# A change to a kernel

A Trainium2 kernel in Tile for eight cores. Each change is traced through the code before it is run; then its result is given, and at the end why.

## The inputs

From the reference program:

~~~python
kernel_name = 'mk_recurrent_d1_jaxref_r4_c70a21'
~~~

The reference program's inputs, by name, type and shape, before any split over the cores:

~~~text
L0_attn_x: bfloat16 [4, 1024, 256]
L0_attn_W_q: bfloat16 [256, 256]
L0_attn_W_k: bfloat16 [256, 256]
L0_attn_W_v: bfloat16 [256, 256]
L0_attn_W_o: bfloat16 [256, 256]
L0_ffn_wqkv: bfloat16 [2, 256, 1536]
L0_ffn_q_scale: bfloat16 [2, 64]
L0_ffn_k_scale: bfloat16 [2, 64]
L0_ffn_wo: bfloat16 [2, 512, 256]
L0_ffn_ln_g: bfloat16 [2, 256]
L0_ffn_ln_b: bfloat16 [2, 256]
L0_ffn_w1: bfloat16 [2, 256, 1364]
L0_ffn_b1: bfloat16 [2, 1364]
L0_ffn_w2: bfloat16 [2, 682, 256]
L0_ffn_b2: bfloat16 [2, 256]
~~~

## The kernel

This version passes the check below.

~~~python
import contextlib
import itertools
import ml_dtypes
import numpy as np
from concourse import bass, mybir
from concourse.kernels.custom_comms.operand import DstId, remote_transfer
from concourse.kernels.custom_comms.subchip_allgather import plan
from concourse.libnrt import TRN2_NUM_CORES_PER_NODE, PhysicalAddress, get_dma_mask_from_physical, logical_to_physical_core_id
BF = mybir.dt.bfloat16
F32 = mybir.dt.float32
AF = mybir.ActivationFunctionType
ALU = mybir.AluOpType
ENG = mybir.EngineType
GROUPS = [list(range(8))]
HID = 682
LN_EPS = 1e-5
DH = 64
FILLS = [[0, 2, 2, 1, 1, 1, 3, 4, 4, 2, 2, 3], [1, 2, 1, 1, 1, 1, 2, 2, 2, 1, 1, 1]]
T = [slice(256, 512), slice(0, 256)]
ORDER = (2, 3, 0, 1)
SEGS = [[(1, 0, 2, 0), (3, 2, 2, 256)], [(0, 0, 1, 0), (2, 1, 2, 128), (4, 3, 1, 384)]]
def input_shard_spec():
    return {
        "L0_attn_x": (("core_a", "core_b"), None, None),
        "L0_attn_W_q": ("hbm", None),
        "L0_attn_W_k": ("hbm", None),
        "L0_attn_W_v": ("hbm", None),
    }
def _tables():
    half = np.arange(0, DH, 2, dtype=np.float64)
    inv = 1.0 / 10000.0 ** (half / DH)
    t = np.arange(-128, 512, dtype=np.float64)
    fr = t[:, None] * inv[None, :]
    base = (half + 0.4 * DH) / (1.4 * DH)
    sc = base[None, :] ** ((t[:, None] - 192.0) / 64.0)
    cos, sin = np.cos(fr), np.sin(fr)
    cols = [(cos * sc).T[:, 128:], (sin * sc).T[:, 128:], (cos / sc).T, (sin / sc).T]
    return np.concatenate(cols, 1).astype(ml_dtypes.bfloat16)
def _consts():
    out = np.zeros((128, 512), np.float32)
    p = np.arange(128)
    out[:, 0:128] = np.eye(128)
    out[:, 128:256] = np.eye(128) - 1.0 / 256.0
    out[:, 256:384] = np.where(p[None, :] > p[:, None], -1e30, 0.0)
    out[:, 384:512] = p[:, None] // 32 == p[None, :] // 32
    return out.astype(ml_dtypes.bfloat16)
PIECES = [(0, slice(0, 512)), (1, slice(0, 256)), (1, slice(256, 512))]
def gather(tc, every, fin, halves):
    NODE = TRN2_NUM_CORES_PER_NODE
    same = plan(2, 0) == plan(2, 1)
    with tc.collective(replica_groups=GROUPS, shared_outs=[every[:]], sems=3, alternate_barrier_sems=True) as cc:
        for i in halves:
            for arm in tc.SwitchCoreId([ENG.Pool], n=NODE if same else 4 * NODE):
                node = arm.node_id_4 & 1
                first = arm.logical % NODE // 8 * 8
                cores = [logical_to_physical_core_id(first + r, node, trn_type="TRN2") for r in range(8)]
                me = arm.logical % 8
                pa = PhysicalAddress.from_phys(cores[0])
                masks = [get_dma_mask_from_physical(c, cores[0]) for c in cores]
                for n, (half, cols) in enumerate(PIECES):
                    if half == i:
                        cc.remote_dma_fused([remote_transfer(dst_ids=[DstId(rid=pa.rid, pnc=pa.pnc)], dma_engine_mask=masks[me], remote_sem=cc.sems[n].sem, src=fin[:, i, cols], dst=every[:, i, me, cols])])
                for n, (half, cols) in enumerate(PIECES):
                    if half == i and me == 0:
                        cc.wait_inc(cc.sems[n], sum(m.bit_count() for m in masks), acquire=[every[:, half, :, cols]])
def chunk(c):
    return (c * 128, 128 if c < 5 else 42)
def kernel(tc, ins, outs):
    nc = tc.nc
    sel_np = np.zeros((8, 128, 2), np.float32)
    sel_np[1::2, :, 0] = 1.0
    consts = (nc.inline_tensor(sel_np.reshape(8 * 128, 2), name="sel_tab"), nc.inline_tensor(_tables(), name="rot_tab"), nc.inline_tensor(_consts(), name="cst_tab"))
    pids = (nc.vector.partition_id(), nc.sync.partition_id())
    with tc.tile_pool(name="chk", bufs=1) as chk:
        unsafe = program(tc, ins, outs, consts, pids, chk)
        with tc.If(unsafe != 0):
            program(tc, ins, outs, consts, pids, None)
def program(tc, ins, outs, consts, pids, chk):
    nc = tc.nc
    out = outs[0]
    x = ins["L0_attn_x"]
    mmul = nc.tensor.matmul
    sel_d, tab_d, cst_d = consts
    pid_v, pid_s = pids
    exact = chk is None
    if not exact:
        rcs = chk.tile([128, 128], F32, name="rcs")
        rok = chk.tile([128, 128], F32, name="rok")
        cnt = chk.tile([128, 1], F32, name="cnt")
        cntb = chk.tile([128, 1], BF, name="cntb")
        cnts = chk.tile([128, 8, 1], BF, name="cnts")
        bad = chk.tile([1, 8], F32, name="bad")
        badi = chk.tile([1, 1], mybir.dt.int32, name="badi")
    with contextlib.ExitStack() as ctx:
        E = ctx.enter_context
        cst = E(tc.tile_pool(name="cst", bufs=1))
        wk = E(tc.tile_pool(name="wk", bufs=2))
        psS = E(tc.psum_pool(name="psS", bufs=3))
        psA = E(tc.psum_pool(name="psA", bufs=1))
        psM = E(tc.psum_pool(name="psM", bufs=1))
        E(tc.manual_schedule(engines={ENG.Activation, ENG.DVE, ENG.PE, ENG.Pool}))
        def mm():
            return psM.tile([128, 512], F32, name="mm", tag="mm")
        def mmb():
            return psM.tile([128, 1024], BF, name="mmb", tag="mm")
        def S2():
            return psS.tile([128, 2, 512], F32, name="S2", tag="S2")
        def S2b():
            return psS.tile([128, 2, 1024], BF, name="S2b", tag="S2")
        def rsqrt(dst, src, bias):
            nc.scalar.activation(dst, src, AF.Ln, bias=bias)
            nc.scalar.activation(dst, dst, AF.Exp, scale=-0.5)
        nc.scalar.preload_act_table_set("natural_log_exp_and_others")
        wsrc = cst.tile([128, 512], BF, name="wsrc")
        nc.gpsimd.memset(wsrc[:], 0.5)
        def pre(p, n):
            for _ in range(n):
                mmul(p, wsrc[:, 0:128], wsrc[:], start=True, stop=True)
        hv = pid_v % 2
        half = cst.tile([128, 1], BF, name="half")
        nc.vector.tensor_copy(half[:], wsrc[:, bass.ds(hv * 256, 1)])
        epsc = cst.tile([128, 1], F32, name="epsc")
        nc.gpsimd.memset(epsc[:], LN_EPS)
        tiny = cst.tile([128, 1], F32, name="tiny")
        nc.gpsimd.memset(tiny[:], 1e-30)
        xs = cst.tile([128, 8, 256], BF, name="xs")
        xv = x.rearrange("b (n p) d -> p (b n) d", p=128)
        for i in range(4):
            (nc.sync if i % 2 == 0 else nc.scalar).dma_start(out=xs[:, 2 * i : 2 * i + 2, :], in_=xv[:, 2 * i : 2 * i + 2, :])
        cons = cst.tile([128, 512], BF, name="cons")
        nc.sync.dma_start(out=cons[:], in_=cst_d[:, :])
        ident, cen, negM, heads = cons[:, 0:128], cons[:, 128:256], cons[:, 256:384], cons[:, 384:512]
        wA = {}
        for n in ("q", "k", "v"):
            wA[n] = cst.tile([128, 256], BF, name="wA" + n)
            nc.scalar.dma_start(out=wA[n][:], in_=ins["L0_attn_W_" + n][:, :])
        wrot = [cst.tile([128, 2, 2, 2, 8, 32], BF, name=f"wrot{l}", tag="wrot") for l in range(2)]
        wqkv = [cst.tile([128, 2, 1536], BF, name=f"wqkv{l}", tag="wqkv") for l in range(2)]
        wo = [cst.tile([128, 4, 256], BF, name=f"wo{l}") for l in range(2)]
        w1 = [cst.tile([128, 2, 2 * HID], BF, name=f"w1{l}") for l in range(2)]
        w2 = [cst.tile([128, 6, 256], BF, name=f"w2{l}") for l in range(2)]
        rowt = cst.tile([33, 4 * 256 + 2 * HID], BF, name="rowt")
        rows = [rowt[0:1, :], rowt[32:33, :]]
        qks = [cst.tile([128, 128], BF, name=f"qks{l}") for l in range(2)]
        tab = cst.tile([128, 2304], BF, name="tab")
        tabq = [cst.tile([128, 2, 2, 512], BF, name=f"tabq{l}", tag="tabq") for l in range(2)]
        tabk = [cst.tile([128, 2, 2, 640], BF, name=f"tabk{l}", tag="tabk") for l in range(2)]
        woA = cst.tile([128, 2, 256], BF, name="woA")
        sel = cst.tile([128, 2], F32, name="sel")
        def load_qkv(l, eng):
            eng.dma_start(out=qks[l][:, 0:64], in_=ins["L0_ffn_q_scale"][l : l + 1, :].to_broadcast([128, 64]))
            eng.dma_start(out=qks[l][:, 64:128], in_=ins["L0_ffn_k_scale"][l : l + 1, :].to_broadcast([128, 64]))
            eng.dma_start(out=wqkv[l][:], in_=ins["L0_ffn_wqkv"][l].rearrange("(k p) n -> p k n", p=128))
            for i in range(4) if l == 0 else ():
                eng.dma_start(out=tab[32 * i : 32 * i + 32, :], in_=tab_d[:, :])
        def load_rest(l, eng):
            eng.dma_start(out=wo[l][:], in_=ins["L0_ffn_wo"][l].rearrange("(k p) n -> p k n", p=128))
            eng.dma_start(out=rows[l][:, 0:256], in_=ins["L0_ffn_ln_g"][l : l + 1, :])
            eng.dma_start(out=rows[l][:, 256:512], in_=ins["L0_ffn_ln_b"][l : l + 1, :])
            eng.dma_start(out=rows[l][:, 512:768], in_=ins["L0_ffn_b2"][l : l + 1, :])
            eng.dma_start(out=rows[l][:, 1024 : 1024 + 2 * HID], in_=ins["L0_ffn_b1"][l : l + 1, :])
            eng.dma_start(out=w1[l][:], in_=ins["L0_ffn_w1"][l].rearrange("(k p) n -> p k n", p=128))
            eng.dma_start(out=w2[l][:, 0:5, :], in_=ins["L0_ffn_w2"][l, 0:640].rearrange("(k p) n -> p k n", p=128))
            eng.dma_start(out=w2[l][0:42, 5, :], in_=ins["L0_ffn_w2"][l, 640:682])
        load_qkv(0, nc.sync)
        nc.sync.dma_start(out=sel[:], in_=sel_d[bass.ds(pid_s * 128, 128), :])
        load_rest(0, nc.sync)
        nc.sync.dma_start(out=woA[:], in_=ins["L0_attn_W_o"].rearrange("(k p) n -> p k n", p=128))
        load_rest(1, nc.sync)
        load_qkv(1, nc.sync)
        WT = {n: cst.tile([128, 2, 2, 4, 32], BF, name="WT" + n) for n in ("q", "k")}
        for n in ("q", "k"):
            nc.gpsimd.memset(WT[n][:], 0.0)
        xnT = cst.tile([128, 2, 129 + 1024], BF, name="xnT")
        nc.gpsimd.memset(xnT[:, :, 0:129], 0.0)
        VA = cst.tile([128, 8, 8, 17], BF, name="VA")
        nc.gpsimd.memset(VA[:, :, :, 16:17], 1.0)
        ones = cst.tile([128, 64], BF, name="ones")
        nc.gpsimd.memset(ones[:], 1.0)
        zrow = cst.tile([33, 128], BF, name="zrow")
        nc.gpsimd.memset(zrow[:], 0.0)
        inv256 = cst.tile([128, 128], BF, name="inv256")
        nc.gpsimd.memset(inv256[:], 1.0 / 256.0)
        ncen = cst.tile([128, 128], BF, name="ncen")
        nc.gpsimd.memset(ncen[:], -1.0 / 256.0)
        WTv = cst.tile([128, 2, 128], BF, name="WTv")
        QT = cst.tile([128, 2, 1024], BF, name="QT")
        KT = cst.tile([128, 2, 1024], BF, name="KT")
        KM = cst.tile([128, 4, 2, 1024], BF, name="KM", tag="KM")
        for i in range(2):
            nc.gpsimd.memset(KM[:].bitcast(F32)[:, :, :, 256 * i : 256 * i + 256], 0.0)
        woT = cst.tile([128, 3, 256], BF, name="woT")
        oA = cst.tile([128, 8, 2, 4, 16], BF, name="oA")
        oP = cst.tile([128, 512], BF, name="oP")
        def k_apart(half):
            for j in range(4):
                r, t = slice(32 * j, 32 * j + 32), slice(512 * half, 512 * half + 512)
                nc.gpsimd.tensor_copy(KM[r, j, :, t], KT[r, :, t])
        def a_prep():
            pt = S2b()
            for i, n in enumerate(("k", "q", "v")):
                for k in range(2):
                    nc.tensor.transpose(pt[:, 0, 256 * i + 128 * k : 256 * i + 128 * k + 128], wA[n][:, 128 * k : 128 * k + 128], ident)
            for i, n in enumerate(("k", "q", "v")):
                for k in range(2):
                    v = pt[:, 0, 256 * i + 128 * k : 256 * i + 128 * k + 128]
                    if n == "v":
                        nc.scalar.copy(out=WTv[:, k, :], in_=v)
                    else:
                        nc.scalar.copy(out=WT[n][:, k, :, :, 0:16], in_=v.rearrange("p (g h d) -> p g h d", g=2, h=4))
        def a_qkv():
            for n, dst in (("k", KT), ("q", QT)):
                S = S2()
                for g in range(2):
                    for k in range(2):
                        mmul(S[:, g, :], WT[n][:, k, g].rearrange("p a b -> p (a b)"), xnT[:, k, 129:641], start=(k == 0), stop=(k == 1))
                nc.scalar.copy(out=dst[:, :, 0:512], in_=S[:])
                if n == "k":
                    k_apart(0)
                yield
            p = mm()
            for b in range(4):
                for k in range(2):
                    mmul(p[:, 128 * b : 128 * b + 128], xnT[:, k, 129 + 128 * b : 257 + 128 * b], WTv[:, k, :], start=(k == 0), stop=(k == 1))
            nc.scalar.copy(out=VA[:, 0:4, :, 0:16], in_=p[:].rearrange("p (n h d) -> p n h d", n=4, h=8))
            yield
        def a_qkv1():
            tok = slice(641, 1153)
            for n, dst in (("k", KT), ("q", QT)):
                S = S2()
                for g in range(2):
                    for k in range(2):
                        mmul(S[:, g, :], WT[n][:, k, g].rearrange("p a b -> p (a b)"), xnT[:, k, tok], start=(k == 0), stop=(k == 1))
                nc.scalar.copy(out=dst[:, :, 512:1024], in_=S[:])
                if n == "k":
                    k_apart(1)
                yield
            p = S2()[:, 0, :]
            for b in range(4):
                for k in range(2):
                    mmul(p[:, 128 * b : 128 * b + 128], xnT[:, k, 641 + 128 * b : 769 + 128 * b], WTv[:, k, :], start=(k == 0), stop=(k == 1))
            nc.scalar.copy(out=VA[:, 4:8, :, 0:16], in_=p.rearrange("p (n h d) -> p n h d", n=4, h=8))
        def a_units(depth):
            pend = []
            def group(qh, g):
                acc, nk = [], 4 * qh + 4
                def pv(kb, hp, P):
                    if not acc:
                        acc.append(psA.tile([128, 4, 4, 17], F32, name="acc", tag="acc"))
                    for j in range(2):
                        jj = 2 * hp + j
                        for q in range(max(0, kb - 4 * qh), 4):
                            mmul(acc[0][:, q, jj, :], P[:, j, 128 * q : 128 * q + 128], VA[:, kb, 4 * g + jj, :], start=(kb == 0 and jj == 0 and q == 0), stop=(kb == nk - 1 and jj == 3 and q == 3))
                    if (kb, hp) == (nk - 1, 1):
                        u0 = 64 + 32 * qh + 16 * g
                        rc = wk.tile([128, 16], F32, name="rcA") if exact else rcs[:, u0 : u0 + 16]
                        rc = rc[:, 0:16].rearrange("p (a b) -> p a b", a=4)
                        nc.vector.reciprocal(rc.unsqueeze(3), acc[0][:, :, :, 16:17])
                        nc.vector.tensor_tensor(oA[:, 4 * qh : 4 * qh + 4, g], acc[0][:, :, :, 0:16], rc.unsqueeze(3).to_broadcast([128, 4, 4, 16]), op=ALU.mult)
                return pv
            for qh in range(2):
                for g in range(2):
                    nk = 4 * qh + 4
                    pv = group(qh, g)
                    if exact:
                        nmA = wk.tile([128, 4, 4], BF, name="nmA")
                        for q in range(4):
                            n = 128 * (4 * qh + q + 1)
                            for jj in range(4):
                                r = slice(32 * jj, 32 * jj + 32)
                                S = S2()
                                lhs = QT[r, g, 512 * qh + 128 * q : 512 * qh + 128 * q + 128]
                                for b in range((n + 511) // 512):
                                    w = min(512, n - 512 * b)
                                    last = n <= 512 * b + 512
                                    mmul(S[:, b, 0:w], lhs, KT[r, g, 512 * b : 512 * b + w], start=True, stop=not last)
                                    if last:
                                        mmul(S[:, b, w - 128 : w], ident, negM, start=False, stop=True)
                                mx = wk.tile([128, 1], F32, name="mx")
                                nc.vector.tensor_reduce(mx[:], S[:].rearrange("p a b -> p (a b)")[:, 0:n], axis=mybir.AxisListType.X, op=ALU.max)
                                nc.vector.tensor_scalar(nmA[:, q, jj : jj + 1], mx[:], -1.0, None, op0=ALU.mult)
                    for kb in range(nk):
                        q0 = max(0, (kb - 4 * qh) * 128)
                        for hp in range(2):
                            S = S2()
                            for j in range(2):
                                jj = 2 * hp + j
                                mmul(S[:, j, q0:512], KM[:, jj, g, 128 * kb : 128 * kb + 128], QT[:, g, 512 * qh + q0 : 512 * qh + 512], start=True, stop=not exact)
                                for q in range(q0 // 128, 4) if exact else ():
                                    mmul(S[:, j, 128 * q : 128 * q + 128], nmA[:, q, jj : jj + 1].to_broadcast([128, 128]), ident, start=False, stop=(q == 3))
                            P = wk.tile([128, 2, 512], BF, name="PA", bufs=depth + 2)
                            nc.scalar.activation(P[:, :, q0:512], S[:, :, q0:512], AF.Exp, scale=0.25)
                            if kb >= 4 * qh:
                                v = P[:, :, q0 : q0 + 128]
                                nc.gpsimd.affine_select(v, v, pattern=[[0, 2], [1, 128]], base=0, channel_multiplier=-1, compare_op=ALU.is_ge, fill=0.0)
                            pend.append((pv, kb, hp, P))
                            if len(pend) > depth:
                                f, *a = pend.pop(0)
                                f(*a)
                            yield
            for f, *a in pend:
                f(*a)
        mv8 = cst.tile([128, 8, 2], F32, name="mv8")
        nm8 = cst.tile([128, 8], F32, name="nm8")
        rs8 = cst.tile([128, 8], F32, name="rs8")
        xn8 = cst.tile([128, 8, 256], BF, name="xn8", tag="h")
        def ln_stats(i):
            st = wk.tile([128, 6], F32, name="st")
            nc.vector.bn_stats(st[:], xs[:, i, :])
            nc.vector.bn_aggr(mv8[:, i, :], st[:])
        def ln_rs(g):
            rs = rs8[:, 4 * g : 4 * g + 4]
            rsqrt(rs, mv8[:, 4 * g : 4 * g + 4, 1], epsc[:])
            nc.vector.scalar_tensor_tensor(nm8[:, 4 * g : 4 * g + 4], mv8[:, 4 * g : 4 * g + 4, 0], -1.0, rs, op0=ALU.mult, op1=ALU.mult)
        def ln_xn(i, act):
            if act:
                nc.scalar.activation(xn8[:, i, :], xs[:, i, :], AF.Identity, scale=rs8[:, i : i + 1], bias=nm8[:, i : i + 1])
            else:
                nc.vector.tensor_scalar(xn8[:, i, :], xs[:, i, :], mv8[:, i, 0:1], rs8[:, i : i + 1], op0=ALU.subtract, op1=ALU.mult)
        def ln_tr(g, act, n):
            pt = S2b()
            for i in range(4 * g, 4 * g + 4):
                for k in range(2):
                    c = 512 * k + 128 * (i - 4 * g)
                    nc.tensor.transpose(pt[:, 0, c : c + 128], xn8[:, i, k * 128 : k * 128 + 128], ident)
            o, v = xnT[:, :, 129 + g * 512 : 641 + g * 512], pt[:, 0, :].rearrange("p (k t) -> p k t", k=2)
            if act:
                nc.scalar.copy(out=o, in_=v)
            else:
                nc.vector.tensor_copy(o, v)
            pre(S2()[:, 0, :], n)
        qc = [cst.tile([128, 4], F32, name=f"qc{l}") for l in range(2)]
        gb = [cst.tile([128, 6], F32, name=f"gb{l}") for l in range(2)]
        b1c = [cst.tile([128, 12], F32, name=f"b1c{l}") for l in range(2)]
        def prep_rot(l):
            wv = wqkv[l][:, :, 0:1024].rearrange("p k (i h s d) -> p k i h s d", i=2, h=8, s=2)
            for r in range(2):
                for k in range(2):
                    nc.gpsimd.tensor_copy(wrot[l][:, k, :, r], wv[:, k, :, :, r])
        def prep_scales(l):
            pc = mm()
            for i in range(4):
                for j in range(4):
                    mmul(pc[32 * j : 32 * j + 32, i : i + 1], qks[l][0:1, 32 * i : 32 * i + 32], ones[0:1, 0:1], start=True, stop=True, tile_position=(0, 32 * j))
            nc.vector.tensor_copy(qc[l][:], pc[:, 0:4])
        def prep_tab(l):
            for i, t in enumerate((tabq[l], tabk[l])):
                n = 512 + 128 * i
                for cs in range(2):
                    for r in range(2):
                        nc.vector.tensor_scalar(t[:, cs, r, :], tab[:, 1024 * i + n * cs : 1024 * i + n * cs + n], qc[l][:, 2 * i + r : 2 * i + r + 1], None, op0=ALU.mult)
                    yield
        def prep_ffn(l):
            o1 = ones[32 * l : 32 * l + 1, 0:1]
            S = mm()
            pc, pb = S[:, 0:6], S[:, 16:28]
            for j in range(3):
                for k in range(2):
                    mmul(pc[:, 2 * j + k : 2 * j + k + 1], rows[l][:, 256 * j + 128 * k : 256 * j + 128 * k + 128], o1, start=True, stop=True)
            nc.vector.tensor_copy(gb[l][:], pc[:, 0:6])
            lnb = wk.tile([128, 2], BF, name="lnb")
            nc.vector.tensor_copy(lnb[:], pc[:, 2:4])
            yield
            mmul(pb[:, 0:12], zrow[32 * l : 32 * l + 1, :], zrow[32 * l : 32 * l + 1, 0:12], start=True, stop=False)
            cols = [(part, c, *chunk(c)) for part in range(2) for c in range(6)]
            for part, c, s, w in cols:
                mmul(pb[0:w, 6 * part + c : 6 * part + c + 1], rows[l][:, 1024 + part * HID + s : 1024 + part * HID + s + w], o1, start=False, stop=False)
            for part, c, s, w in sorted(cols, key=lambda a: a[3]):
                for k in range(2):
                    mmul(pb[0:w, 6 * part + c : 6 * part + c + 1], w1[l][:, k, part * HID + s : part * HID + s + w], lnb[:, k : k + 1], start=False, stop=(part == 1 and c == 4 and k == 1))
            nc.vector.tensor_copy(b1c[l][:], pb[:, 0:12])
        def pair_exchange(recv, send):
            NODE = TRN2_NUM_CORES_PER_NODE
            same = plan(2, 0) == plan(2, 1)
            with tc.collective(replica_groups=GROUPS, shared_outs=[recv], sems=1, alternate_barrier_sems=True) as cc:
                for arm in tc.SwitchCoreId([ENG.Pool], n=NODE if same else 4 * NODE):
                    me = arm.logical % NODE
                    peer = logical_to_physical_core_id(me ^ 1, arm.node_id_4 & 1, trn_type="TRN2")
                    mask = get_dma_mask_from_physical(arm.pa.phys, peer)
                    pa = PhysicalAddress.from_phys(peer)
                    cc.remote_dma_fused([remote_transfer(dst_ids=[DstId(rid=pa.rid, pnc=pa.pnc)], dma_engine_mask=mask, remote_sem=cc.sems[0].sem, src=send(me % 2), dst=recv)])
                cc.wait_inc(cc.sems[0], 16, acquire=[recv])
        class Unit:
            def __init__(self, l, xin, qkT, i, G, n_pre=0):
                self.l, self.i = l, i
                self.own = own = G < 2
                self.n = n = 512 if own else 256
                self.q = qkT[:, i, G, :, 128:640] if own else qkT[:, 1, :, :, 0:128]
                self.tt = wk.tile([128, 2, 2, 512], BF, name="tt", bufs=2)
                self.sq = wk.tile([128, 2, 512], BF, name="sq", bufs=2)
                self.sb = wk.tile([128, 2, 512], BF, name="sb", bufs=3)
                self.S = S2()
                pre(self.S[:, 0, :], n_pre)
                for g, k in ((G, 0), (G, 1)) if own else ((0, 0), (0, 1), (1, 0), (1, 1)):
                    for r in range(2):
                        o = self.S[:, r, :] if own else self.S[:, r, 128 * g : 128 * g + 128]
                        w = wrot[l][:, k, i, r, 4 * g : 4 * g + 4].rearrange("p h d -> p (h d)")
                        mmul(o, w, xin[:, k, 129 - k : 641 - k] if own else xin[:, k, 1 - k : 129 - k], start=(k == 0), stop=(k == 1))
            def copy(self):
                nc.scalar.copy(out=self.sb[:, :, 0 : self.n], in_=self.S[:, :, 0 : self.n])
            def squares(self):
                b = self.sb[:, :, 0 : self.n]
                nc.vector.tensor_tensor(self.sq[:, :, 0 : self.n], b, b, op=ALU.mult)
            def products(self):
                if self.own:
                    t = tabk[self.l][:, :, :, 128:640] if self.i else tabq[self.l][:]
                    nc.vector.tensor_tensor(self.tt[:], self.sb[:].unsqueeze(1).to_broadcast([128, 2, 2, 512]), t, op=ALU.mult)
                    return
                b = self.sb[:, :, 0:256].rearrange("p r (c t) -> p r c t", c=2)
                for cs in range(2):
                    o = self.tt[:, cs, :, 0:256].rearrange("p r (c t) -> p r c t", c=2)
                    nc.vector.tensor_tensor(o, b, tabk[self.l][:, cs, :, 0:128].unsqueeze(2).to_broadcast([128, 2, 2, 128]), op=ALU.mult)
            def adds(self, eng):
                v = lambda cs, r: self.tt[:, cs, r, 0 : self.n] if self.own else self.tt[:, cs, r, 0 : self.n].rearrange("p (c t) -> p c t", c=2)
                o = lambda r: self.q[:, r] if self.own else self.q[:, :, r]
                eng.tensor_tensor(o(0), v(0, 0), v(1, 1), op=ALU.subtract)
                eng.tensor_tensor(o(1), v(0, 1), v(1, 0), op=ALU.add)
            def sums(self):
                self.ps = mm()
                for r in range(2):
                    mmul(self.ps[:, 0 : self.n], heads, self.sq[:, r, 0 : self.n], start=(r == 0), stop=(r == 1))
            def inv(self):
                self.ri = wk.tile([128, 512], F32, name="ri", bufs=3)
                ln = wk.tile([128, 512], F32, name="lnr", bufs=1)
                nc.scalar.activation(ln[:, 0 : self.n], self.ps[:, 0 : self.n], AF.Ln, bias=tiny[:])
                nc.scalar.activation(self.ri[:, 0 : self.n], ln[:, 0 : self.n], AF.Exp, scale=-0.5)
            def scale(self):
                w = self.n if self.own else 128
                for g in range(self.n // w):
                    q = self.q if self.own else self.q[:, g]
                    ri = self.ri[:, w * g : w * g + w].unsqueeze(1).to_broadcast([128, 2, w])
                    nc.vector.scalar_tensor_tensor(q, ri, 1e12, q, op0=ALU.min, op1=ALU.mult)
        def b_v(l, xin, vt, b, n, copy, n_pre=0):
            S = S2()
            pre(S[:, 0, :], n_pre)
            for i in range(n):
                c0 = (b + i) * 128 + 1
                for k in range(2):
                    mmul(S[:, i, :], xin[:, k, c0 - k : c0 - k + 128], wqkv[l][:, k, 1024:1536], start=(k == 0), stop=(k == 1))
            copy(vt[:, b : b + n, :, 0:64], S[:, 0:n].rearrange("p n (a b) -> p n a b", a=8))
        if exact:
            nmB = cst.tile([128, 8, 5, 1], BF, name="nmB")
            hal = cst.tile([128, 1], BF, name="hal")
            nc.vector.tensor_scalar(hal[:], sel[:, 0:1], 1.0, 1e30, op0=ALU.subtract, op1=ALU.mult)
        def b_max(qkT, G):
            for j in range(4):
                p = slice(32 * j, 32 * j + 32)
                S = S2()
                for w in range(4):
                    o = S[:, w // 2, 256 * (w % 2) : 256 * (w % 2) + 256]
                    for r in range(2):
                        mmul(o, qkT[p, 0, G, r, 128 + 128 * w : 256 + 128 * w], qkT[p, 1, G, r, 128 * w : 128 * w + 256], start=(r == 0 and w % 2 == 0), stop=False, tile_position=(32 * j, 0))
                    if w == 0:
                        mmul(o[:, 0:128], ident, hal[:].to_broadcast([128, 128]), start=False, stop=False)
                    mmul(o[:, 0:128], negM, ident, start=False, stop=False)
                    mmul(o[:, 128:256], ident, negM, start=False, stop=(w % 2 == 1))
                mx = wk.tile([128, 4], F32, name="mxB")
                nc.vector.tensor_reduce(mx[:].rearrange("p (a b) -> p a b", a=2), S[:].rearrange("p a (b c) -> p a b c", b=2), axis=mybir.AxisListType.X, op=ALU.max)
                nc.vector.tensor_scalar(nmB[:, 4 * G + j, 0:4, 0], mx[:], -1.0, None, op0=ALU.mult)
                nc.vector.tensor_tensor(nmB[:, 4 * G + j, 4], nmB[:, 4 * G + j, 0], hal[:], op=ALU.add)
        def b_score(qkT, G, t, n):
            if exact and t == 0:
                b_max(qkT, G)
            S = [S2(), S2()]
            pre(S[0][:, 0, :], n)
            for kb, w, n, c in SEGS[t]:
                for r in range(2):
                    for j in range(4):
                        p = slice(32 * j, 32 * j + 32)
                        mmul(S[j // 2][:, j % 2, c : c + 128 * n], qkT[p, 1, G, r, kb * 128 : kb * 128 + 128], qkT[p, 0, G, r, 128 + w * 128 : 128 + (w + n) * 128], start=(c == 0 and r == 0), stop=False, tile_position=(32 * j, 0))
            Ps = []
            for a in range(2):
                for j in range(2):
                    for i in range(4) if exact else ():
                        m = nmB[:, 4 * G + 2 * a + j, 4 if t == 1 and i == 0 else i]
                        mmul(S[a][:, j, 128 * i : 128 * i + 128], m.to_broadcast([128, 128]), ident, start=False, stop=False)
                    mmul(S[a][:, j, :].rearrange("p (a b) -> p a b", a=4)[:, t::2, :], negM, ident.unsqueeze(1).to_broadcast([128, 2, 128]), start=False, stop=True)
                P = wk.tile([128, 2, 4, 128], BF, name="P", bufs=6)
                nc.scalar.activation(P[:].rearrange("p a b c -> p a (b c)"), S[a][:], AF.Exp, scale=8.0)
                v = P[:, :, 1 - t :: 2, :]
                nc.gpsimd.affine_select(v, v, pattern=[[0, 2], [0, 2], [-1, 128]], base=0, channel_multiplier=1, compare_op=ALU.is_ge, fill=0.0)
                Ps.append(P)
            return Ps
        def b_pv(l, vt, hp, Ps):
            oN = wk.tile([128, 4, 2, 64], BF, name="oN", bufs=3)
            num = S2()
            for j in range(2):
                nv = num[:, j, 0:260].rearrange("p (w d) -> p w d", w=4)
                for t in range(2):
                    for kb, w, n, c in SEGS[t]:
                        for i in range(n):
                            mmul(nv[:, w + i, :], Ps[t][:, j, c // 128 + i, :], vt[:, kb, 2 * hp + j, :], start=(t == 0 and c + i == 0), stop=(t == 1 and c + 128 * i == 384))
            nv = num[:, :, 0:260].rearrange("p j (w d) -> p j w d", w=4)
            u0 = 32 * l + 8 * hp
            rc = wk.tile([128, 8], F32, name="rc") if exact else rcs[:, u0 : u0 + 8]
            rc = rc[:, 0:8].rearrange("p (a b) -> p a b", a=2)
            nc.vector.reciprocal(rc.unsqueeze(3), nv[:, :, :, 64:65])
            nc.vector.tensor_tensor(oN[:].rearrange("p w j d -> p j w d"), nv[:, :, :, 0:64], rc.unsqueeze(3).to_broadcast([128, 2, 4, 64]), op=ALU.mult)
            return oN
        def b_tr(oT, hp, oN):
            pt = mmb()
            for w in range(4):
                nc.tensor.transpose(pt[:, 128 * w : 128 * w + 128], oN[:, w].rearrange("p a b -> p (a b)"), ident)
            nc.vector.tensor_copy(oT[:, hp, :], pt[:, 0:512])
        def b_layer(l, xin, x1, qkT, vt, oT, fills, side):
            nc.gpsimd.tensor_copy(vt[:, 1:5, :, 64:65], ones[:, 0:32].rearrange("p (a b c) -> p a b c", a=4, b=8))
            nc.gpsimd.tensor_copy(vt[:, 0, :, 64:65], sel[:, 0:1].unsqueeze(1).to_broadcast([128, 8, 1]))
            U = lambda i, G, n=0: Unit(l, xin, qkT, i, G, n)
            Ps, oN = {}, {}
            def score(G, t, k):
                for a, P in enumerate(b_score(qkT, G, t, k)):
                    Ps.setdefault(2 * G + a, []).append(P)
            def work(u, eng=None):
                u.products()
                u.adds(eng or nc.vector)
            def step():
                fill(next(fills))
            q0 = U(0, 0)
            q0.copy()
            q0.squares()
            step()
            k0 = U(1, 0)
            k0.copy()
            next(side, None)
            q0.sums()
            work(q0)
            q0.inv()
            k0.squares()
            h = U(1, 2)
            next(side, None)
            k0.sums()
            work(k0)
            h.copy()
            k0.inv()
            q0.scale()
            h.squares()
            step()
            q1 = U(0, 1)
            next(side, None)
            h.sums()
            work(h)
            q1.copy()
            h.inv()
            k0.scale()
            q1.squares()
            step()
            next(side, None)
            k1 = U(1, 1)
            q1.sums()
            work(q1)
            h.scale()
            k1.copy()
            q1.inv()
            k1.squares()
            score(0, 0, 0)
            b_v(l, xin, vt, 1, 2, nc.scalar.copy)
            next(side, None)
            k1.sums()
            work(k1)
            q1.scale()
            k1.inv()
            step()
            k1.scale()
            next(side, None)
            step()
            b_v(l, xin, vt, 3, 2, nc.vector.tensor_copy)
            score(0, 1, 0)
            step()
            b_v(l, xin, vt, 0, 1, nc.scalar.copy)
            step()
            score(1, 0, 0)
            fill(1)
            oN[0] = b_pv(l, vt, 0, Ps[0])
            step()
            score(1, 1, 0)
            fill(1)
            oN[1] = b_pv(l, vt, 1, Ps[1])
            b_tr(oT, 0, oN[0])
            step()
            if l == 0:
                prep_scales(1)
                for _ in prep_tab(1):
                    pass
            b_tr(oT, 1, oN[1])
            step()
            oN[2] = b_pv(l, vt, 2, Ps[2])
            step()
            oN[3] = b_pv(l, vt, 3, Ps[3])
            b_tr(oT, 2, oN[2])
            step()
            S = S2()
            for hp in range(4):
                if hp == 2:
                    b_tr(oT, 3, oN[3])
                for dc in (1, 0):
                    mmul(S[:, dc, :], wo[l][:, hp, dc * 128 : dc * 128 + 128], oT[:, hp, :], start=(hp == 0), stop=(hp == 3))
            for a, n in ((255, 257), (0, 255)):
                for dc in (1, 0):
                    nc.vector.tensor_tensor(x1[:, dc, 1 + a : 1 + a + n], S[:, dc, a : a + n], xin[:, dc, 129 + a : 129 + a + n], op=ALU.add)
        def edge(x1, ev):
            pair_exchange(ev[:], lambda h: x1[:, 1, 511:513])
            nc.vector.tensor_scalar(x1[:, 1, 0:1], ev[:, 1:2], sel[:, 0:1], None, op0=ALU.mult)
        def b_ln(l, x1, side):
            prep = prep_ffn(l)
            h = cst.tile([128, 2, 512], BF, name="h", tag="h")
            X = [S2(), S2()]
            sq = wk.tile([128, 2, 512], BF, name="lsq", tag="sq", bufs=2)
            rstd = wk.tile([128, 512], F32, name="rstd", tag="lnr", bufs=1)
            for i, t in enumerate(T):
                for c in range(2):
                    for k in range(2):
                        mmul(X[i][:, 0, 256 * c : 256 * c + 256], cen if k == c else ncen[:], x1[:, k, 1 - k + t.start : 1 - k + t.stop], start=(k == 0), stop=(k == 1))
            for i in range(2):
                nc.scalar.activation(sq[:, i], X[i][:, 0, :], AF.Square)
            next(side, None)
            next(prep)
            for i in range(2):
                for c in range(2):
                    mmul(X[i][:, 1, 0:256], inv256[:], sq[:, i, 256 * c : 256 * c + 256], start=(c == 0), stop=(c == 1))
            for i, t in enumerate(T):
                rsqrt(rstd[:, t], X[i][:, 1, 0:256], epsc[:])
            nc.scalar.preload_act_table_set("gelu_and_others")
            next(side, None)
            for i, t in enumerate(T):
                for c in range(2):
                    nc.vector.scalar_tensor_tensor(h[:, c, t], X[i][:, 0, 256 * c : 256 * c + 256], gb[l][:, c : c + 1], rstd[:, t], op0=ALU.mult, op1=ALU.mult)
            next(prep, None)
            next(side, None)
            return h
        def b_ffn(l, h, down, between):
            hid = cst.tile([128, 6, 512], BF, name="hid", tag="hid")
            placed = []
            for n in range(6):
                i, c0 = n // 3, 2 * (n % 3)
                S = S2()
                for j in range(2):
                    s, w = chunk(c0 + j)
                    for part in (1, 0):
                        for k in range(2):
                            mmul(S[0:w, j, 256 * part : 256 * part + 256], w1[l][:, k, part * HID + s : part * HID + s + w], h[:, k, T[i]], start=(k == 0), stop=(k == 1))
                g = wk.tile([128, 2, 256], BF, name="g", bufs=2)
                for j in range(2):
                    w = chunk(c0 + j)[1]
                    nc.scalar.activation(g[0:w, j], S[0:w, j, 256:512], AF.Gelu, bias=b1c[l][0:w, 6 + c0 + j : 7 + c0 + j])
                for j in range(2):
                    c = c0 + j
                    w = chunk(c)[1]
                    nc.vector.scalar_tensor_tensor(hid[0:w, c, T[i]], S[0:w, j, 0:256], b1c[l][0:w, c : c + 1], g[0:w, j], op0=ALU.add, op1=ALU.mult)
                between(n)
                placed.append((i, c0))
                while len(placed) > (2 if n in (1, 2, 4) else 1):
                    half, c = placed.pop(0)
                    down(hid, half, c)
                    down(hid, half, c + 1)
                    if c == 4:
                        yield half
            down(hid, 1, 4)
            down(hid, 1, 5)
            yield 1
        ua = a_units(3)
        def fill(n):
            for _ in range(n):
                next(ua, None)
        xB = cst.tile([128, 2, 641], BF, name="xB")
        x1a = cst.tile([128, 2, 513], BF, name="x1a")
        x1b = cst.tile([128, 2, 513], BF, name="x1b")
        x2 = cst.tile([128, 2, 641], BF, name="x2")
        ev = [cst.tile([128, 2], BF, name=f"ev{l}") for l in range(2)]
        hr = cst.tile([128, 2, 129], BF, name="hr")
        hm = cst.tile([128, 2, 129], BF, name="hm")
        def attn_tiles(l):
            return (cst.tile([128, 2, 2, 2, 640], BF, name=f"qkT{l}", tag="qkT"), cst.tile([128, 5, 8, 65], BF, name=f"vt{l}", tag="vt"),
                    cst.tile([128, 4, 512], BF, name=f"oT{l}", tag="oT"))
        pre(S2()[:, 0, :], 8)
        for i in range(4):
            ln_stats(i)
        ln_rs(0)
        a_prep()
        pre(S2()[:, 0, :], 8)
        ln_stats(4)
        for i in range(4):
            ln_xn(i, i % 2)
        for i in range(5, 8):
            ln_stats(i)
        ln_rs(1)
        ln_tr(0, False, 3)
        for i in range(4, 8):
            ln_xn(i, i % 2)
        prep_rot(0)
        prep_scales(0)
        qkv0, qkv1 = a_qkv(), a_qkv1()
        ln_tr(1, False, 0)
        next(qkv0)
        next(qkv0)
        next(qkv0)
        nc.vector.tensor_copy(xB[:], xnT[:, :, bass.ds(hv * 512, 641)])
        for _ in prep_tab(0):
            pass
        qkT, vt, oT = attn_tiles(0)
        b_layer(0, xB, x1a, qkT, vt, oT, iter(FILLS[0]), itertools.chain(qkv0, qkv1))
        edge(x1a, ev[0])
        fill(1)
        prep_rot(1)
        xo = cst.tile([128, 4, 256], BF, name="xo")
        wsel = cst.tile([128, 2, 256], BF, name="wsel")
        def side0():
            fill(1)
            yield
            nc.vector.tensor_copy(xo[:], xs[:, bass.ds(hv * 4, 4), :])
            pt = S2b()[:, 0, :]
            for e in range(2):
                for k in range(2):
                    nc.tensor.transpose(pt[:, 256 * k + 128 * e : 256 * k + 128 * e + 128], woA[:, e, 128 * k : 128 * k + 128], ident)
            nc.vector.tensor_copy(woT[:, 0:2, :], pt[:, 0:512].rearrange("p (k d) -> p k d", k=2))
            yield
            nc.vector.tensor_copy(woT[:, 2, :], woT[:, 0, :])
            nc.vector.tensor_copy(wsel[:], woT[:, bass.ds(hv, 2), :])
        h = b_ln(0, x1a, side0())
        dn = []
        def down0(hid, i, c):
            if c == 0:
                dn.append(S2()[:, 0, :] if i else mm())
            s, w = chunk(c)
            for dc in range(2):
                mmul(dn[i][:, 256 * dc : 256 * dc + 256], w2[0][0:w, c, dc * 128 : dc * 128 + 128], hid[0:w, c, T[i]], start=(c == 0 and dc == 0), stop=(c == 5 and dc == 1))
        def res(i, o, a):
            for dc in range(2):
                nc.vector.scalar_tensor_tensor(o[:, dc], dn[i][:, 256 * dc + a : 256 * dc + 256], gb[0][:, 4 + dc : 5 + dc], x1a[:, dc, 1 + T[i].start + a : 1 + T[i].stop], op0=ALU.add, op1=ALU.add)
        for i in b_ffn(0, h, down0, lambda n: None):
            if i == 0:
                res(0, hm, 127)
                pair_exchange(hr[:].rearrange("p a b -> p (a b)"), lambda h: hm[:].rearrange("p a b -> p (a b)"))
            else:
                nc.scalar.preload_act_table_set("natural_log_exp_and_others")
                fill(1)
            res(i, x2[:, :, 129 + T[i].start : 129 + T[i].stop], 0)
        nc.vector.tensor_scalar(x2[:, :, 0:129], hr[:], sel[:, 0:1], None, op0=ALU.mult)
        qkT, vt, oT = attn_tiles(1)
        b_layer(1, x2, x1b, qkT, vt, oT, iter(FILLS[1]), iter(()))
        edge(x1b, ev[1])
        oAf = oA[:].rearrange("p n g h d -> p (n g h d)")
        every = cst.tile([128, 2, 8, 512], BF, name="every", tag="KM")
        fin = cst.tile([128, 2, 512], BF, name="fin")
        ov = out.rearrange("b (h n p) d -> p n (b h) d", h=2, n=4, p=128)
        oO = cst.tile([128, 512], BF, name="oO")
        sA = cst.tile([128, 2, 512], BF, name="sA")
        oS = cst.tile([128, 2, 512], BF, name="oS")
        yt = []
        def side1():
            y_start(0, 0)
            fill(48)
            pair_exchange(oP[:], lambda h: oAf[:, 512 * (1 - h) : 1024 - 512 * h])
            if not exact:
                nc.gpsimd.memset(every[:].bitcast(F32), 0.0)
            nc.vector.tensor_copy(oO[:], oAf[:, bass.ds(hv * 512, 512)])
            yield
            y_start(0, 1)
            pt.append(psA.tile([128, 2, 512], BF, name="oT", tag="acc"))
            tr(0, oO)
            yield
            tr(1, oP)
            for e in range(2):
                nc.scalar.copy(out=oS[:, e], in_=pt[0][:, e])
        def y_start(i, j):
            if j == 0:
                yt.append(mm() if i else S2()[:, 0, :])
            b = ORDER[2 * i + j]
            y = yt[i][:, 256 * j : 256 * j + 256]
            mmul(y, ones[32:33, 0:1].to_broadcast([1, 128]), rows[1][:, 512:768], start=(j == 0), stop=False)
            for k in range(2):
                mmul(y[:, 128 * k : 128 * k + 128], x1b[:, k, 1 + 128 * b : 129 + 128 * b], ident, start=False, stop=False)
        pt = []
        def tr(e, src):
            for b in range(4):
                nc.tensor.transpose(pt[0][:, e, 128 * b : 128 * b + 128], src[:, 128 * b : 128 * b + 128], ident)
        def between(n):
            if n == 2:
                y_start(1, 0)
                y_start(1, 1)
            if n in (1, 2):
                S = psA.tile([128, 512], F32, name="sA", tag="acc")
                for j in range(2):
                    b = ORDER[2 * n - 2 + j]
                    for e in range(2):
                        mmul(S[:, 256 * j : 256 * j + 256], oS[:, e, 128 * b : 128 * b + 128], wsel[:, e, :], start=(e == 0), stop=(e == 1))
                nc.scalar.activation(sA[:, n - 1], S[:], AF.Copy, scale=0.5)
            if n == 4 and not exact:
                S = psA.tile([128, 512], F32, name="bad", tag="acc")
                mmul(S[0:1, 0:8], ones[:, 0:1], cnts[:].rearrange("p a b -> p (a b)"), start=True, stop=True)
                nc.vector.tensor_scalar(bad[:], S[0:1, 0:8], float(128 * 128), None, op0=ALU.not_equal)
                with nc.allow_low_precision("counts of at most 8"):
                    nc.vector.tensor_reduce(badi[:], bad[:], axis=mybir.AxisListType.X, op=ALU.add)
        h = b_ln(1, x1b, side1())
        if not exact:
            nc.vector.tensor_scalar(rok[:], rcs[:], 1e-26, None, op0=ALU.is_ge)
            nc.vector.scalar_tensor_tensor(rok[:], rcs[:], 1e17, rok[:], op0=ALU.is_le, op1=ALU.mult)
            nc.vector.tensor_reduce(cnt[:], rok[:], axis=mybir.AxisListType.X, op=ALU.add)
            nc.vector.tensor_copy(cntb[:], cnt[:])
            with tc.collective(replica_groups=GROUPS, shared_outs=[cnts[:]], sems=1) as cc:
                cc.remote_dma_broadcast_einops(cnts[:], cntb[:], remote_sem=cc.sems[0], repeat="R p f -> S p R f")
                cc.wait_inc(cc.sems[0], 16, acquire=[cnts[:]])
        def down1(hid, i, c):
            s, w = chunk(c)
            for j in range(2):
                b = ORDER[2 * i + j]
                mmul(yt[i][:, 256 * j : 256 * j + 256], hid[0:w, c, 128 * b : 128 * b + 128], w2[1][0:w, c, :], start=False, stop=(c == 5 and j == 1))
        def halves():
            for i in b_ffn(1, h, down1, between):
                th = wk.tile([128, 512], F32, name="th", bufs=1)
                gg = wk.tile([128, 512], BF, name="gg")
                for half, cols in PIECES:
                    if half == i:
                        b = ORDER[2 * i + cols.start // 256]
                        n = (cols.stop - cols.start) // 256
                        nc.scalar.activation(th[:, cols], yt[i][:, cols], AF.Tanh, scale=0.5)
                        nc.vector.scalar_tensor_tensor(gg[:, cols], th[:, cols], 1.0, yt[i][:, cols], op0=ALU.add, op1=ALU.mult)
                        nc.vector.tensor_tensor(gg[:, cols], gg[:, cols], sA[:, i, cols], op=ALU.mult)
                        nc.vector.tensor_tensor(fin[:, i, cols], gg[:, cols], xo[:, b : b + n, :].rearrange("p a b -> p (a b)"), op=ALU.add)
                yield i
        def store(i):
            for j in range(2):
                (nc.scalar if i and j else nc.sync).dma_start(out=ov[:, ORDER[2 * i + j]], in_=every[:, i, :, 256 * j : 256 * j + 256])
        if exact:
            with tc.collective(replica_groups=GROUPS, shared_outs=[every[:]], sems=2) as cc:
                for i in halves():
                    cc.remote_dma_broadcast_einops(every[:, i], fin[:, i, :], remote_sem=cc.sems[i], repeat="R p f -> S p R f")
                for i in range(2):
                    cc.wait_inc(cc.sems[i], 16, acquire=[every[:, i]])
                    store(i)
            return None
        gather(tc, every, fin, halves())
        for i in range(2):
            store(i)
        return nc.values_load(badi[:], min_val=0, max_val=8)
~~~

## The check

Each version is built for the chip and then run in the instruction-level simulator with its race detector on. The run must end, and the outputs must be finite and agree with the reference within bounds. A version can fail by a data race, a semaphore race, a deadlock, NaN or inf, wrong values, a read of memory that it has not written, or a refusal by the build. The simulator fills memory that was never written with NaN and refuses most reads of bytes that still belong to an earlier tile. Tile gives a tile its slot at its first write; tiles of one tag take their slots in the order in which the code first writes them, while other ready work may be reordered; a deadlock over slots is found when the kernel is built.

## Change 1, to the kernel above

~~~diff
--- before.py
+++ after.py
@@ -15,7 +15,7 @@
 HID = 682
 LN_EPS = 1e-5
 DH = 64
-FILLS = [[0, 2, 2, 1, 1, 1, 3, 4, 4, 2, 2, 3], [1, 2, 1, 1, 1, 1, 2, 2, 2, 1, 1, 1]]
+FILLS = [[0, 2, 2, 1, 1, 1, 3, 3, 3, 2, 2, 4], [1, 2, 1, 1, 1, 1, 2, 2, 2, 1, 1, 1]]
 T = [slice(256, 512), slice(0, 256)]
 ORDER = (2, 3, 0, 1)
 SEGS = [[(1, 0, 2, 0), (3, 2, 2, 256)], [(0, 0, 1, 0), (2, 1, 2, 128), (4, 3, 1, 384)]]
~~~

### Trace

1. The diff has one hunk. `FILLS[0]` goes from `[0, 2, 2, 1, 1, 1, 3, 4, 4, 2, 2, 3]` to `[0, 2, 2, 1, 1, 1, 3, 3, 3, 2, 2, 4]`. It alters how many `a_units` steps are issued at steps 8, 9 and 12 of `b_layer(0, ...)`. Touched by moved steps: tags `S2` (3 slots of two banks), `acc` (1), `PA` (5), and the buffers `KM`, `QT`, `VA`, `oA`, `rcs`. No shape or index changes.

2. Totals. Old sum: 0+2+2+1+1+1+3+4+4+2+2+3 = 25. New sum: 0+2+2+1+1+1+3+3+3+2+2+4 = 24. The two `fill(1)` calls in the layer add 2 in each case. So one unit fewer is issued in layer 0. Total units: qh=0 gives 2 groups × 4 kb × 2 = 16; qh=1 gives 2 × 8 × 2 = 32; 48 in all.

3. Does the missing unit get issued before its consumer? `side1` runs `fill(48)`, and `fill` uses `next(ua, None)`, so it drains the generator, including the trailing `for f, *a in pend`. Units after layer 0: `fill(1)` after `edge`, 1 in `side0`, 1 in the `b_ffn(0)` loop; layer 1 list sums to 16, plus 2. Old: 27+3+18 = 48 units before `side1`; the 49th `next` flushes `pend`. New: 26+3+18 = 47; `fill(48)` issues unit 48, then flushes. `oA` is complete before `pair_exchange(oP[:], ...)` and before `oO` is copied.

4. Number of `step()` calls in `b_layer`: after q0.squares (1), h.squares (2), q1.squares (3), k1.inv (4), k0-style `k1.scale` then step (5), after b_v 3 and score(0,1) (6), after b_v 0 (7), after oN[0] (8), after b_tr 0 (9), after b_tr 1 (10), after oN[2] (11), after b_tr 2 (12). Twelve entries, twelve calls; no `StopIteration`.

5. Do units read `KT`/`QT`/`VA` of the second half before `a_qkv1` writes them? The first qh=1 unit is number 17. Cumulative before step 8: 0+2+2+1+1+1+3 = 10, then `fill(1)` 11. Old: 15, `fill(1)` 16, 20. New: 14, 15, 18. So unit 17 now comes at step 9 still. The `side` chain is called at six places: after k0.copy, after U(1,2), after U(0,1), before U(1,1), after b_v(1,2), and after k1.scale. `qkv0` was advanced three times already; a first `next` finishes it and chain moves to `qkv1`'s first yield. `qkv1` yields twice, then the third call ends it and writes `VA[:, 4:8]`. All are issued by the third call, before step 3. Unit 17 comes later.

6. Single-slot `acc`: group (0,0) has units 1–8, (0,1) 9–16, (1,0) 17–32. Depth 3 delays `pv` by three units, so a group's last `pv` runs when the third unit of the next group is issued. The next group's first `pv`, which first writes its `acc`, is issued after that, at the fourth. The reciprocal and multiply reading the old `acc` precede it in code. Shifting counts keeps this relative order, as every `pv` is in one FIFO.

7. Could the delayed tail put an `acc` first write after `psA`'s later `oT`, `sA`? `pt.append(psA.tile(... "oT", tag="acc"))` is issued after the first `yield` of `side1`, after `fill(48)` flushed. The last group's `acc` is read before. Does the flush of three items hold? At unit 48, `pend` reaches 4 and pops one; three remain for the flush. `PA` has 5 slots, and P tiles live are at most 4.

8. `S2` slots: with manual schedule, can a moved unit hold a slot in a cycle? At step 8, `oN[0]`'s `num` is already read by DVE instructions issued earlier; each unit allocates one S, read by its Exp right after. At step 12, four units run just before `S = S2()` for the output projection; `b_tr(3)` in it uses `mm`. No live `S2` tile spans step 12: `oN[3]`'s num is consumed inside `b_pv`. In `side1`, `y_start(0, 0)` holds one S2 in `yt[0]`, and `b_ln`'s `X` holds two at that time. `X` is two, plus `yt` one: all three slots. `side1`'s first part runs at the first `next(side)`, after the Squares, before `X[i][:, 1]` is written.

9. Does `fill(48)` there still take an `S2`? Under the old counts only the flush ran: `pv` uses `acc`, no `S2`. Now unit 48 executes `S = S2()` in the non-exact program. Its slot must come from one of the three live tiles; the last readers of `X[0]` and `X[1]` are the later `scalar_tensor_tensor` reading `X[i][:, 0, ...]`. PE would wait on the release of one of them, while the matmuls `mmul(X[i][:, 1, 0:256], inv256[:], ...)` and so the DVE reads are behind unit 48 on PE in program order under `manual_schedule`. `yt[0]` is released only after `down1`. That is a cycle.

10. The count in step 3 is confirmed: layer 1 list 1+2+1+1+1+1+2+2+2+1+1+1 = 16, and `b_layer` adds two. Old 25+2+1+1+1+16+2 = 48 exactly; new 47. So the forecast is a slot cycle in `S2` found at build.

Verdict before the run: it deadlocks (chance of passing: 4 in 100).

### Result

The version deadlocked.

~~~text
concourse.bass_interp.DeadlockException: Deadlock detected!
Tile S2_2381 (needed by I-2382, InstMatmult from kernel.py::288) is waiting for a slot of tag 'S2' (without tag= or offset=, a tile's tag is its name) of pool 'psS' (bufs=3); all of that tag's slots are held by S2_2363, S2_2364, S2_2377.
If the tiles on a line above must be live at the same time, raise bufs= for their tag or give some of them another tag.
Core 0, ins I-2383, InstMatmult from kernel.py::288 deadlocked waiting for instruction I-2382, InstMatmult from kernel.py::288 to start in instruction I-2383
Core 0, ins I-2385, InstActivation from kernel.py::292 deadlocked waiting for instruction I-2383, InstMatmult from kernel.py::288 to complete in instruction I-2385
Core 0, ins I-2385, InstActivation from kernel.py::292 deadlocked waiting for instruction I-2382, InstMatmult from kernel.py::288 to complete in instruction I-2385
Core 0, ins I-2386, InstTensorScalarAffineSelect from kernel.py::295 deadlocked waiting for instruction I-2385, InstActivation from kernel.py::292 to complete in instruction I-2386
Core 0, ins I-2387, InstMatmult from kernel.py::253 deadlocked waiting for instruction I-2383, InstMatmult from kernel.py::288 to start in instruction I-2387
Core 0, ins I-2388, InstMatmult from kernel.py::253 deadlocked waiting for instruction I-2387, InstMatmult from kernel.py::253 to start in instruction I-2388
Core 0, ins I-2389, InstMatmult from kernel.py::253 deadlocked waiting for instruction I-2387, InstMatmult from kernel.py::253 to start in instruction I-2389
Core 0, ins I-2390, InstMatmult from kernel.py::253 deadlocked waiting for instruction I-2389
~~~

## Trying a fix

Step 9 found it: S2_2381 with I-2382 is unit 48; the held S2_2363 and S2_2364 are `X`, S2_2377 is `yt[0]`. One unit must return before `side1`. Placing it in `FILLS[0]`'s last entry keeps the shorter steps 8 and 9 and restores every later position.

~~~diff
--- before.py
+++ after.py
@@ -16,5 +16,5 @@
 LN_EPS = 1e-5
 DH = 64
-FILLS = [[0, 2, 2, 1, 1, 1, 3, 3, 3, 2, 2, 4], [1, 2, 1, 1, 1, 1, 2, 2, 2, 1, 1, 1]]
+FILLS = [[0, 2, 2, 1, 1, 1, 3, 3, 3, 2, 2, 5], [1, 2, 1, 1, 1, 1, 2, 2, 2, 1, 1, 1]]
 T = [slice(256, 512), slice(0, 256)]
 ORDER = (2, 3, 0, 1)
~~~

The first list again sums to 25, so 48 units precede `side1`, and its `fill(48)` only flushes `pend` without taking an `S2`. Step 12 now issues units 23 to 27 with no `S2` tile held across it; `PA` keeps its depth. The exact program's group maxima start at units 17 and 33, which stay at the passing version's steps. The remaining risk is an unseen ordering at step 12. Chance of passing: 95 in 100.

The patched version passed the check.

The run confirms that the patched version builds and passes; it was not run on a chip. The patch cures the fault: all 48 units are again issued before `side1`, with no added wait and nothing hidden from the check. Steps 8 and 9 keep the change's shorter entries. Given up is the smaller total for layer 0, as the last entry is 5 instead of 4. The exact program also computes group maxima ahead of units 1 and 9; these are issued at steps 2 and 7, which neither edit moves. The result does not test other placements of the missing unit.

## Why change 1 failed

The rule comes from `bufs=3` of pool `psS` and the order that `manual_schedule` keeps: while three `S2` tiles are live, PE may not be asked for a fourth ahead of the PE work on which the release of every one of them depends. What protected `side1` was that the calls before it asked for at least 48 units, here exactly 48: all of them were already issued, so its `fill(48)` only flushed `pend` into `acc` and took no `S2`.

On a chip. The build stops while the instructions are being ordered, so no program exists and nothing reaches a chip.

The trace in hindsight. The trace reached the real cause. Steps 3, 8, 9 and 10 decide the case, and they hold. The failing run settles that no `S2` slot was free at unit 48. I-2385 and I-2386, an activation and an affine select, fit that unit, whose `kb` is 7, and the matmuls from I-2387 fit the `pv` work queued behind it. The patched version issues one more unit at step 12 and passes, which bears out the count; unit 17 is issued at step 9 in all three versions.

To carry over. When fill counts that pace a generator are edited, sum them against its total number of units, and check what the drain call at the end must still allocate while the surrounding code holds every slot of that tag.
